# A change to a kernel

A Trainium2 kernel in raw Bass for eight cores. Each change is traced through the code before it is run; then its result is given, and at the end why.

## The inputs

From the reference program:

~~~python
kernel_name = 'mk_perceiver_d2_seqx_r4_91d9c7'
~~~

The reference program's inputs, by name, type and shape, before any split over the cores:

~~~text
x: float32 [4, 64, 1024]
ctx_4096: float32 [4, 1024, 1024]
L0_xattn_x1_scale: float32 [1]
L0_xattn_x1_zp: float32 [1]
L0_xattn_x2_scale: float32 [1]
L0_xattn_x2_zp: float32 [1]
L0_attn_w_qkv: float32 [1536, 1024]
L0_attn_w_o: float32 [1024, 1024]
L0_ffn_weight: float32 [1024, 1024]
L0_ffn_bias: float32 [1024]
L0_ffn_gate_w: float32 [8, 1024]
L0_ffn_in_channel_scale: float32 [8, 1024]
L0_ffn_out_channel_scale: float32 [8, 1024]
L1_xattn_Wq: float32 [1024, 4096]
L1_xattn_Wk: float32 [1024, 512]
L1_xattn_Wv: float32 [1024, 512]
L1_xattn_Wo: float32 [4096, 1024]
L1_attn_w_qkv: float32 [6144, 1024]
L1_attn_w_dense: float32 [1024, 4096]
L1_ffn_gate_qweight: int32 [128, 2752]
L1_ffn_gate_scales: float32 [8, 2752]
L1_ffn_gate_qzeros: int32 [8, 344]
L1_ffn_gate_g_idx: int32 [1024]
L1_ffn_up_qweight: int32 [128, 2752]
L1_ffn_up_scales: float32 [8, 2752]
L1_ffn_up_qzeros: int32 [8, 344]
L1_ffn_up_g_idx: int32 [1024]
L1_ffn_down_qweight: int32 [344, 1024]
L1_ffn_down_scales: float32 [21, 1024]
L1_ffn_down_qzeros: int32 [21, 128]
L1_ffn_down_g_idx: int32 [2752]
~~~

## The kernel

This version passes the check below. Parts that the changes do not touch are left out, as marked.

~~~python
from contextlib import ExitStack
import numpy as np
import concourse.bass as bass
from concourse import mybir
F32 = mybir.dt.float32
BF16 = mybir.dt.bfloat16
I32 = mybir.dt.int32
U8 = mybir.dt.uint8
ALU = mybir.AluOpType
ACT = mybir.ActivationFunctionType
AX = mybir.AxisListType.X
CORES = 8
P = 128
B, S, D = 4, 64, 1024
HALF = D // 2
KT = D // P
# ... lines 17 to 24 left out
KTX = NKX // P + 1
# ... lines 26 to 28 left out
INTER, PACK = 2752, 8
RI = INTER // PACK
RB = [(0, 128), (128, 128), (256, RI - 256)]
IQ = INTER // 4
PIECES = [(0, 512), (512, IQ - 512)]
S3W = IQ + PIECES[1][1]
GROUPS = 8, INTER // 128
ND = 24
NS = 288
SOWN = S // 2
SMALL = 16 * 11
STREAM = [("ctxT0", 1), ("kvx", 4), ("ctx", 4), ("ctxT1", 1), ("q0", 4), ("kv0", 2), ("ctxT2", 1), ("wo0", 4),
# ... lines 41 to 68 left out
def build(nc, a, y_d):
    with ExitStack() as ctx:
        def sb(name, shape, dt):
            return ctx.enter_context(nc.sbuf_tensor(name, shape, dt))
        def sems(names):
            return [ctx.enter_context(nc.semaphore(n)) for n in names.split()]
        V, A, M, G = nc.vector, nc.scalar, nc.tensor, nc.gpsimd
# ... lines 76 to 83 stand in the diff
        own = sb("own", [P, S], F32)
        mask = sb("mask", [P, S], F32)
        st = sb("st", [P, 192], F32)
        ring = sb("ring", [P, NF, CH], F32)
        region_a = sb("region_a", [P, 24576], BF16)
        region_b = sb("region_b", [P, 17920], BF16)
        region_c = sb("region_c", [P, 19200], BF16)
        stage = sb("stage", [P, 3 * NS], F32)
        ps = ctx.enter_context(nc.psum_tensor("ps", [P, 8, 512], F32))
        class Carve:
            def __init__(self, region, at=0):
                self.at, self.region = at // 2, region
            def __call__(self, n, dt=BF16):
                size = n if dt == BF16 else 2 * n
                r = self.region[:, self.at:self.at + size]
                self.at += size
                assert self.at <= self.region.shape[1], self.at * 2
                return r if dt == BF16 else r.bitcast(dt)
# ... lines 102 to 107 left out
        def bank(i, n=1):
            return ps[:, i:i + n, :].rearrange("p b c -> p (b c)")
        def half(h):
            return slice(64 * h, 64 * h + 64)
        w_in = sems(" ".join(f"w_in{i}" for i in range(NF)))
        w_first = sems("w_first0 w_first1")
        split_hi_done, split_lo_done, w_used = sems("split_hi_done split_lo_done w_used")
        const_in, small_in, x_in, pads_set = sems("const_in small_in x_in pads_set")
        dve_step, = sems("dve_step")
# ... lines 117 to 133 left out
        ln_stat, ln_swapped, ln_var, ln_std, ln_rows, x_new = sems("ln_stat ln_swapped ln_var ln_std ln_rows x_new")
        tr_done, tr_act, tr_dve = sems("tr_done tr_act tr_dve")
# ... lines 136 to 151 left out
        def ln_finish(k):
            V.wait_ge(ln_std, k + 1)
            dchain(V.reciprocal(rstd, std))
            V.tensor_scalar(ln[:], x[:], mean_var[:, 0:1], rstd, ALU.subtract, ALU.mult).then_inc(ln_rows, 1)
        TURN_BANKS = ((0, 2), (0, 1), (0, 2), (0, 1), (0, 1), (6, 7))
        def turn_tensor(n):
            for b in range(4):
                ins = M.transpose(bank(TURN_BANKS[n][b // 2])[:, b % 2 * P:(b % 2 + 1) * P], ln[:, b * P:(b + 1) * P], ident[:])
# ... lines 160 to 165 left out
        def turn_scalar(n):
            A.wait_ge(tr_done, 2 * n + 1)
            A.copy(blocks_of(xT[:], 0, 2), turned(bank(TURN_BANKS[n][0]), 2)).then_inc(tr_act, 1)
        def turn_vector(n):
            V.wait_ge(tr_done, 2 * n + 2)
            V.tensor_copy(blocks_of(xT[:], 2, 2), turned(bank(TURN_BANKS[n][1]), 2)).then_inc(tr_dve, 1)
# ... lines 172 to 174 left out
        def xT_of(k):
            return xT[:, k, :]
        par = column(4)
        rcp1, rcp2, ss = column(1), column(1), column(1)
        par_ready, q1_rows, code_act, code_done = sems("par_ready q1_rows code_act code_done")
        ca = Carve(region_a)
        wkv = [ca(KT * D).rearrange("p (k n) -> p k n", k=KT) for _ in range(2)]
        ctxT = [ca(2 * CH).rearrange("p (s k n) -> p s k n", s=2, k=KT) for _ in range(2)]
        cb = Carve(region_b)
        kx = [cb(KVX * NKX).rearrange("p (h c) -> p h c", h=KVX) for _ in range(2)]
        vx = [cb(KTX * KVX * HDX).rearrange("p (t c) -> p t c", t=KTX) for _ in range(2)]
        kv_done, kv_hi, kv_lo = sems("kv_done kv_hi kv_lo")
# ... lines 187 to 195 left out
        def split_hi(name, i, halves=(0, 1)):
# ... lines 197 to 199 left out
            for h in halves:
# ... lines 201 to 205 left out
                A.copy(split_target(name, i)[0][:, c], slot(g)[:, c]).then_inc(split_hi_done, 1)
        def split_lo(name, i, halves=(0, 1)):
            g = split_chunk(name, i)
            hi, lo = split_target(name, i)
            for h in halves:
                V.wait_ge(split_hi_done, SPLIT_AT[g, h])
                c = slice(h * CH // 2, (h + 1) * CH // 2)
                V.tensor_tensor(lo[:, c], slot(g)[:, c], hi[:, c], ALU.subtract).then_inc(split_lo_done, 1)
        def kv_steps(n, ks):
            c, r = n // 4, n % 4
            out = kv_bank(n)
            for k in ks:
                for pi, (a_, w) in enumerate(PAIRS):
                    f, l = k == 0 and pi == 0, k == KT - 1 and pi == 2
# ... lines 220 to 240 left out
        def kv_scalar(n):
            A.wait_ge(kv_done, n + 1)
            A.copy(*kv_target(n, 0)).then_inc(kv_hi, 1)
        def kv_vector(n):
            V.wait_ge(kv_hi, n + 1)
            dst, src = kv_target(n, 1)
            V.tensor_tensor(dst, src, kv_target(n, 0)[0], ALU.subtract).then_inc(kv_lo, 1)
        c1 = Carve(region_c)
# ... lines 249 to 263 left out
        (rot_done, v_ready, qk_turned, q_act, k_act, k_dve, sc_done0, sm_in, sm_exp, probs_ready, pt_done0, pt_act0,
         pt_dve0, av_done0, av_act0, av_dve0) = sems(
# ... lines 266 to 269 left out
        scales0 = c1(2 * D, F32).rearrange("p (a c) -> p a c", a=2)
        gate0 = c1(KT * 8, F32).rearrange("p (k e) -> p k e", k=KT)
        routeT = c1(P, F32)
        route, rt_max, rt_sum = column(8), column(1), column(1)
        (sign_done, xh_done, route_done, route_in, route_exp, route_ready, routeT_done, routeT_ready, scales_done, scaled,
         oscale_kept) = sems("sign_done xh_done route_done route_in route_exp route_ready routeT_done routeT_ready "
                             "scales_done scaled oscale_kept")
        c3 = Carve(region_c)
        qx = [c3(HX * S).rearrange("p (h t) -> p h t", h=HX) for _ in range(2)]
        qrow3 = [c3(HALF, F32) for _ in range(2)]
        krow3 = c3(HALF, F32)
        lat = c3(UNITS * S, F32).rearrange("p (n c) -> p n c", c=S)
        ca5 = Carve(region_a)
        qw = ca5(2 * INTER, I32).rearrange("p (m n) -> p m n", m=2)
        hot = ca5(2 * PACK * P)
        assert ca5.at <= 2 * KT * D
        ca3 = Carve(region_a, ca5.at * 2)
        probx = [ca3(NKX, F32) for _ in range(2)]
        at_hot3 = ca3.at
        pTx = [ca3(KTX * P).rearrange("p (t c) -> p t c", t=KTX) for _ in range(2)]
        orow = [ca3(P, F32) for _ in range(2)]
        ox = ca3(HX * S, F32).rearrange("p (h t) -> p h t", h=HX)
        FFN_C = c3.at * 2 + 2304
        TURN_QX = (0, 1, 5, 1)
        mx, nmax, den, rden = (column(2) for _ in range(4))
        esum = column(4).rearrange("p (u c) -> p u c", u=2)
        mx_lat = column(UNITS)
        (xl_done, qrow_done, trq_done, qx_hi, qx_lo, latkv_done, latv_hi, latv_lo, krow_ready, trk_done, latk_hi,
         latk_lo, lat_done, lat_kept, lat_max, sx_done, mx_step, den_step, nmax_ready, ex_done, px_done, px_hi,
         px_lo, pv_done, o_ready, ot_done, ox_done) = sems(
            "xl_done qrow_done trq_done qx_hi qx_lo latkv_done latv_hi latv_lo krow_ready trk_done latk_hi "
# ... lines 301 to 305 left out
        c4 = Carve(region_b)
        qrow1 = [c4(HALF, F32) for _ in range(2)]
        krow1 = c4(HALF, F32)
        qT1 = [c4(8 * S, F32).rearrange("p (h t) -> p h t", h=8) for _ in range(2)]
        kT1 = c4(KV1 * S, F32).rearrange("p (h t) -> p h t", h=KV1)
        AT_V1 = c4.at * 2
        v1 = c4(KV1 * HD1, F32).rearrange("p (j c) -> p j c", j=KV1)
        prob1 = [c4(4 * S, F32).rearrange("p (i c) -> p i c", i=4) for _ in range(2)]
        pT1 = [c4(2 * P, F32).rearrange("p (i c) -> p i c", i=2) for _ in range(2)]
        att1 = c4(H1 * S, F32).rearrange("p (h t) -> p h t", h=H1)
        (krow1_ready, trk1_done, kT1_ready, v1_ready, qrow1_ready, trq1_done, qT1_ready, sc_done1, sm_in1, sm_exp1,
         probs1, pt_done1, pT1_ready, av_done1, att1_ready) = sems(
            "krow1_ready trk1_done kT1_ready v1_ready qrow1_ready trq1_done qT1_ready sc_done1 sm_in1 sm_exp1 "
            "probs1 pt_done1 pT1_ready av_done1 att1_ready")
        WD_BANK = 4
        cc5 = Carve(region_c, FFN_C)
# ... lines 322 to 329 stand in the diff
        hotT = cc6((2 * PACK + ND) * 32, F32).rearrange("p (c g) -> p c g", g=32)
        szd = cc6(D, F32)
        szd3 = szd.rearrange("p (c j) -> p c j", j=PACK)
        zd = cc6(D // PACK, I32)
        assert cc6.at * 2 <= FFN_C
# ... lines 335 to 346 stand in the diff
        gT, iota = sb("gT", [P, n_tables], I32), sb("iota", [P, 32], F32)
        spread_of, level = sb("spread_of", [P, 96], F32), column(4)
        gTf, gTn = column(n_tables), column(n_tables)
# ... lines 350 to 357 stand in the diff
        DOWN_ITEMS = [(e + 2 * b, rb) for e in range(2) for rb in range(3) for b in range(4)]
# ... lines 359 to 365 stand in the diff
            return ring[:, g, o:o + 1024]
        def w_pair(i):
            return w_slot(i).rearrange("p (h n) -> p h n", h=2)
        def w_four(i):
            w = PIECES[1][1]
            return w_slot(i)[:, 0:4 * w].rearrange("p (b i n) -> p b i n", b=2, i=2)
        POOL_FIRST = 12
# ... lines 373 to 379 stand in the diff
            return 6 if VEC_NO[i] % 2 == 0 else 0
        def pools_below(i):
            return sum(k < i for k in POOL_UNITS)
        def vecs_below(i):
            return i - pools_below(i)
        def made(eng, i):
            if i in POOL_NO:
                eng.wait_ge(weight_pool, POOL_NO[i] + 1)
# ... lines 388 to 394 stand in the diff
                (q0, w), code = PIECES[q // 2], (codes[m] if j % 2 else qw[:, m, :]).bitcast(U8)
                if q < 2:
# ... lines 397 to 403 stand in the diff
            if i < NP and i % 3 == 2:
                return pair[:, :, 0:2 * PIECES[1][1]].rearrange("p b (i n) -> p b i n", i=2)
            return pair if i < NP else pair[0:RB[DOWN_ITEMS[i - NP][1]][1]]
        def pool_rows(i):
            return P if i < NP else RB[DOWN_ITEMS[i - NP][1]][1]
        def group_rows(m):
            return slice(64 * m, 64 * m + GROUPS[0])
        def gu_bank(m, q):
            return bank(((4, 5), (2, 3))[m][q])
        def tile(c):
            return slice(SOWN * c, SOWN * (c + 1))
        def down_tile(u):
            j, rb = DOWN_ITEMS[u]
            return 3 * j + rb, RB[rb][1], j % 2 * 3 + rb, j // 2
# ... lines 418 to 428 left out
        def _(sp):
# ... lines 430 to 437 left out
            for g, h in FIRST_HALVES:
                c = slice(h * CH // 2, (h + 1) * CH // 2)
                sp.dma_start(slot(g)[:, c], a["stream"][g][:, c]).then_inc(w_in[g] if h else w_first[g], 16)
            sp.dma_start(x[:], a["x"]).then_inc(x_in, 16)
            for dst, src in ((ident[:], "ident"), (swap[:], "swap"), (par, "small")):
                sp.dma_start(dst, a[src]).then_inc(const_in, 16)
            for g in range(2, FIRST["q0"]):
                load(g)
            for dst, src in ((mask[:], "mask"), (rope.rearrange("p a c -> p (a c)"), "rope"), (blockmask, "blockmask"),
# ... lines 447 to 449 left out
                sp.dma_start(dst, a[src]).then_inc(small_in, 16)
            for g in range(FIRST["q0"], FIRST["k1"] + NF):
# ... lines 452 to 456 left out
            for dst, src in ((szd[0:32], a["s_d"]), (zd[0:32], a["z_d"])):
                sp.dma_start(dst, src).then_inc(ffn_in, 16)
# ... lines 459 to 461 left out
            for dst, src in ((qd[:, 0:2], a["qd"][0:256].rearrange("(r p) n -> p r n", p=P)),
                             (qd[0:RI - 256, 2], a["qd"][256:RI])):
                sp.dma_start(dst, src).then_inc(qd_in, 16)
# ... lines 465 to 468 left out
        def _(_g):
# ... lines 470 to 472 left out
            G.tensor_copy(identh[:], ident[:]).then_inc(identh_set, 1)
# ... lines 474 to 483 left out
            for i, (src, c, n) in enumerate(parts):
# ... lines 485 to 491 left out
                dst = (s3_all if src == "s3_gu" else s3d)[:, c:c + n]
                d = int(src == "s3_d")
                second, third = level[:, d:d + 1], level[:, 2 + d:3 + d]
                step(G.tensor_scalar(dst, f, second, None, ALU.mult))
                step(G.tensor_tensor(rest, f, dst, ALU.subtract))
                step(G.tensor_scalar(dst, rest, third, None, ALU.mult))
                step(G.tensor_tensor(rest, rest, dst, ALU.subtract))
                step(G.tensor_scalar(dst, rest, 1.0, None, ALU.mult))
            G.engine_nop().then_inc(s3_set, 1)
            for n, i in enumerate(POOL_UNITS):
                if i < NW:
                    G.wait_ge(w_used, USE_NO[LAST + i // 2])
                elif i - NW < NP:
                    G.wait_ge(gu_used, i - NW + 1)
                G.wait_ge(code_kept, n + 1)
                G.wait_ge(scale_kept, n + 1)
                rows = pool_rows(i)
                G.tensor_tensor(w_slot(i)[0:rows], code_sb[n % 2][0:rows], scale_sb[n % 2][0:rows], ALU.mult
                                ).then_inc(weight_pool, 1)
        @block.tensor
        def _(_m):
            for k in range(KT):
                M.wait_ge(split_lo_done, SPLIT_AT[FIRST["kvx"] + k // 2, k % 2])
                for n in range(4):
                    ins = kv_steps(n, (k,))
                    if k == KT - 1:
# ... lines 518 to 593 left out
            M.transpose(bank(0)[0:8, 0:P], route, ident[:]).then_inc(routeT_done, 1)
# ... lines 595 to 647 left out
            M.wait_ge(xl_done, 1)
# ... lines 649 to 675 left out
            def turn_out(n):
# ... lines 677 to 679 left out
                M.transpose(out_block, orow[n % 2], ident[:]).then_inc(ot_done, 1)
# ... lines 681 to 686 left out
            for n in range(UNITS):
# ... lines 688 to 701 left out
                for kt in range(KTX):
                    rows = 64 if kt == KTX - 1 else P
                    for pi, (a_, w) in enumerate(PAIRS):
                        ins = M.matmul(pv_block, pTx[a_][0:rows, kt, :], vx[w][0:rows, kt, (n // 4) * P:(n // 4 + 1) * P],
# ... lines 706 to 718 left out
            for i in range(4):
                ins = M.transpose(bank(5)[:, i * P:(i + 1) * P], krow1[:, i * P:(i + 1) * P], ident[:])
# ... lines 721 to 730 left out
            def queries1(b, c0, n):
                for c in range(c0, c0 + n):
                    landed(M, FIRST["q1"] + 4 * b + c)
                    natural_chunk("q1", 4 * b + c, 2, lambda k: xT_of(k % KT), bank(2 + b % 2), c == 0, c == 3)
                    for i in tables_after(4 * b + c):
                        turn_tables(i)
            def turn_queries1(b):
# ... lines 738 to 741 left out
                for i in range(4):
                    ins = M.transpose(bank(5)[:, i * P:(i + 1) * P], qrow1[b % 2][:, i * P:(i + 1) * P], ident[:])
# ... lines 744 to 751 left out
            def turn_probs1(b):
                M.wait_ge(probs1, b + 1)
                for i in range(2):
                    ins = M.transpose(bank(6 + b % 2)[:, 256 + i * P:256 + (i + 1) * P],
                                      prob1[b % 2][:, 2 * i:2 * i + 2, :].rearrange("p h c -> p (h c)"), ident[:])
# ... lines 757 to 789 left out
            def expand(i):
                if i in POOL_NO:
                    if POOL_NO[i] >= 1:
                        M.wait_ge(scale_kept, POOL_NO[i])
                    if i == GATE_FREE:
                        M.wait_ge(sil_done, 2)
                elif VEC_NO[i] >= 2:
                    M.wait_ge(weight_vec, VEC_NO[i] - 1)
                b = expand_bank(i)
                if i < NP:
                    j, m, q = UNIT_ITEMS[i]
                    table = slice((m * PACK + j) * P, (m * PACK + j + 1) * P)
                    for part in range(2 if q == 2 else 1):
                        w = PIECES[q // 2][1]
                        c0 = (PIECES[1][0] if q == 2 else 0) + part * w
                        for h in range(2):
                            r = slice(64 * (q % 2) + 32 * h, 64 * (q % 2) + 32 * h + 3 * GROUPS[0])
                            ins = M.matmul(bank(b + h)[:, part * w:(part + 1) * w], hot[r, table], s3[r, m, c0:c0 + w],
                                           start=True, stop=True, skip_group_check=True)
                else:
                    t, rows, _, _ = down_tile(i - NP)
                    for h in range(2):
# ... lines 812 to 818 stand in the diff
            dense(7, 1)
            M.wait_ge(hot_act, HOT_TURNS)
            M.wait_ge(s3_set, 1)
            M.wait_ge(att1_ready, 8)
            for c in range(8, 16):
                dense(c, 1)
                for i in range(2 * (c - 8), 2 * (c - 7)):
                    expand(i)
# ... lines 827 to 830 left out
            for j in range(PACK):
# ... lines 832 to 835 left out
                if j % 4 == 3:
                    ins.then_inc(xj_done, 1)
            for i in range(NW - 2, NW):
                expand(i)
            M.wait_ge(xj_act, 1)
            M.wait_ge(xj_dve, 1)
            M.wait_ge(rows_set, 1)
            for m in range(2):
                for j in range(PACK):
# ... lines 845 to 851 stand in the diff
                M.wait_ge(zeros_set, 3)
                for c in range(4):
                    M.matmul(gu_bank(m, q)[tile(c), 0:w], xs_sb[group_rows(m), :],
# ... lines 855 to 863 stand in the diff
                if q == 1:
                    made(M, t - 1)
                made(M, t)
                if t == 2:
                    M.wait_ge(xs_ready, 2)
                if t == NP // 2 + 1:
                    M.wait_ge(scale_kept, pools_below(GATE_FREE))
                if t % 24 in (13, 17):
                    zero_products(m, q - 1)
                for c in range(4):
                    w = w_four(t)[:, c % 2, c // 2] if q == 2 else w_pair(t - 1 + c // 2)[:, c % 2]
# ... lines 875 to 893 stand in the diff
                M.matmul(down_block[tile(c)], own[:, tile(c // 2)], x[:, c % 2 * 256:(c % 2 + 1) * 256],
                         start=True, stop=False, skip_group_check=True)
            for u in range(ND):
                t, rows, n, c = down_tile(u)
                ins = M.matmul(hs_block, hotT[0:rows, 2 * PACK + t, :], hT[0:rows, n, tile(c)],
                               start=(u == 0), stop=(u == ND - 1), skip_group_check=True)
# ... lines 900 to 908 stand in the diff
                             w_slot(NP + u)[0:rows, d * 256:(d + 1) * 256], start=False, stop=False, skip_group_check=True)
            M.wait_ge(hs_ready, 1)
            for d in range(4):
                ins = M.matmul(down_block[tile(d)], hs_sb[0:32, :], szd[0:32, d * 256:(d + 1) * 256],
                               start=False, stop=True, skip_group_check=True)
            ins.then_inc(y_done, 1)
        @block.scalar
        def _(_a):
# ... lines 917 to 941 left out
            for h in range(2):
                A.copy(vblk[half(h), :, h * HD0:(h + 1) * HD0],
# ... lines 944 to 946 left out
            A.copy(qT0, bank(0)).then_inc(q_act, 1)
# ... lines 948 to 959 left out
            A.copy(pT0[:, 0:4, :], bank(0).rearrange("p (i c) -> p i c", i=4)).then_inc(pt_act0, 1)
            A.wait_ge(av_done0, 1)
            A.copy(xT[:, 0:4, :], bank(2)[:, 0:256].rearrange("p (j c) -> p j c", j=4)).then_inc(av_act0, 1)
# ... lines 963 to 970 left out
            A.copy(oscale, bank(2)).then_inc(oscale_kept, 1)
            turn_scalar(3)
            kv_scalar(13)
            ln_root(3)
            turn_scalar(4)
# ... lines 976 to 982 stand in the diff
                    A.wait_ge(trq_done, b - 1)
                A.copy(qrow3[b % 2], bank(2 + b % 2)).then_inc(qrow_done, 1)
            def queries_hi(b):
                A.wait_ge(trq_done, b + 1)
                A.copy(blocks_of(qx[0][:, 8 * b:8 * b + 8, :], 0, 4), turned(bank(TURN_QX[b]), 4)).then_inc(qx_hi, 1)
            def latents_kept(h):
                A.wait_ge(lat_done, h + 1)
                A.copy(lat[:, 8 * h:8 * h + 8, :], bank(4).rearrange("p (n c) -> p n c", c=S)).then_inc(lat_kept, 1)
            query_rows(0)
            A.wait_ge(latkv_done, 1)
            A.copy(vx[0][0:S, KTX - 1, :], bank(4)[0:S]).then_inc(latv_hi, 1)
            A.copy(krow3[64:128], bank(4)[64:128]).then_inc(krow_ready, 1)
# ... lines 995 to 998 left out
            A.copy(kx[0][:, :, C:NKX], bank(5)[:, 0:KVX * S].rearrange("p (h c) -> p h c", h=KVX)).then_inc(latk_hi, 1)
# ... lines 1000 to 1006 left out
            def out_columns(n):
                A.wait_ge(ot_done, n + 1)
                A.copy(ox[:, 2 * n:2 * n + 2, :], out_block.rearrange("p (h t) -> p h t", h=2)).then_inc(ox_done, 1)
# ... lines 1010 to 1019 left out
            for n in range(UNITS):
                for q in range(3):
                    A.wait_ge(px_done, 3 * n + q + 1)
                    k = 1 if q == 2 else 4
                    rows = 64 if q == 2 else P
                    if q == 2 and n >= 1:
                        out_columns(n - 1)
                    A.copy(pTx[0][0:rows, 4 * q:4 * q + k, :], key_block(q).rearrange("p (k c) -> p k c", k=k)
# ... lines 1028 to 1034 left out
            A.copy(krow1, bank(0)).then_inc(krow1_ready, 1)
            A.wait_ge(w_used, used("v1", 4))
            for o in range(2):
                A.copy(v1[half(o), 0:4, :], bank(1)[half(0)].rearrange("p (i c) -> p i c", i=4)).then_inc(v1_ready, 1)
            A.wait_ge(trk1_done, 1)
            A.copy(blocks_of(kT1, 0, 4), turned(bank(5), 4)).then_inc(kT1_ready, 1)
            def query_rows1(b):
                A.wait_ge(w_used, used("q1", 4 * b + 4))
                A.copy(qrow1[b % 2], bank(2 + b % 2)).then_inc(qrow1_ready, 1)
            def tables_kept(c):
                for i in tables_after(c):
                    A.wait_ge(hot_done, i + 1)
                    A.copy(hot_target(i), bank(HOT_BANK)).then_inc(hot_act, 1)
            def query_columns1(b):
                A.wait_ge(trq1_done, b + 1)
                A.copy(blocks_of(qT1[b % 2], 0, 4), turned(bank(5), 4)).then_inc(qT1_ready, 1)
            query_rows1(0)
            query_columns1(0)
            for b in range(4):
# ... lines 1054 to 1062 left out
                A.copy(pT1[b % 2], bank(6 + b % 2)[:, 256:512].rearrange("p (i c) -> p i c", i=2)).then_inc(pT1_ready, 1)
# ... lines 1064 to 1066 left out
                for o in range(2):
                    heads = att1[:, 8 * b:8 * b + 8, :].rearrange("p (i o e) t -> p o i (e t)", o=2, e=2)[:, o]
                    A.copy(heads, bank(o)[:, 0:256].rearrange("p (i c) -> p i c", i=2)).then_inc(att1_ready, 1)
            def keep_codes(i):
                n = POOL_NO[i]
                A.wait_ge(unpacked, unpackings(i))
                if n >= 2:
                    A.wait_ge(weight_pool, n - 1)
# ... lines 1075 to 1081 stand in the diff
                keep_scale(i)
            ln_root(5)
            A.wait_ge(xj_done, 1)
            A.copy(xT[:, 0:4, 0:SOWN], bank(4)[:, 0:P].rearrange("p (j t) -> p j t", j=4)).then_inc(xj_act, 1)
            A.activation(mx_lat[:, 0:1], mx_lat[:, 0:1], ACT.Silu)
            for i in POOL_UNITS[2:]:
                if i == GATE_FREE:
                    for q, (q0, w) in enumerate(PIECES):
                        A.wait_ge(gu_used, NP // 2 - 1 + q)
                        A.activation(sil[:, q0:q0 + w], gu_bank(0, q)[:, 0:w], ACT.Silu).then_inc(sil_done, 1)
                if i == min(k for k in POOL_UNITS if k >= NP + EARLY):
                    A.wait_ge(ht_done, 1)
                    A.copy(hT[:, 0:4, :], bank(2).rearrange("p (n c) -> p n c", n=4)).then_inc(ht_act, 1)
# ... lines 1095 to 1097 left out
            A.copy(ln[:, 0:256], down_block).then_inc(y_ready, 1)
        @block.vector
        def _(_v):
# ... lines 1101 to 1108 left out
            V.tensor_tensor(ss, par[:, 0:1], par[:, 2:3], ALU.mult).then_inc(par_ready, 1)
# ... lines 1110 to 1116 left out
            dchain(V.tensor_scalar(ln[:], ln[:], rcp1, par[:, 1:2], ALU.mult, ALU.add))
            dchain(V.tensor_scalar(ln[:], ln[:], 0.0, 255.0, ALU.max, ALU.min))
            dchain(V.tensor_scalar(ln[:], ln[:], MAGIC, -MAGIC, ALU.add, ALU.add))
            V.tensor_scalar(ln[:], ln[:], par[:, 1:2], None, ALU.subtract).then_inc(q1_rows, 1)
            def context_codes(c):
# ... lines 1122 to 1124 left out
                V.tensor_scalar(w, w, -MAGIC, par[:, 3:4], ALU.add, ALU.subtract).then_inc(code_done, 1)
# ... lines 1126 to 1134 left out
            V.scalar_tensor_tensor(out=x[:], in0=bank(1), scalar=ss, in1=x[:], op0=ALU.mult, op1=ALU.add
# ... lines 1136 to 1144 left out
            def rotated(src, dst, rot, n, out, repeats):
                src, dst, rot = (t.rearrange("p (h c) -> p h c", c=HD0) for t in (src, dst, rot))
                f = HD0 // 2
                p = src.shape[0]
                dchain.mark(V.tensor_tensor(dst, src, rope[0:p, 0:1, :].to_broadcast([p, n, HD0]), ALU.mult))
                dchain.mark(V.tensor_tensor(rot[:, :, 0:f], src[:, :, f:HD0], rope[0:p, 1:2, 0:f].to_broadcast([p, n, f]),
                                            ALU.mult))
                dchain(V.tensor_tensor(rot[:, :, f:HD0], src[:, :, 0:f], rope[0:p, 1:2, f:HD0].to_broadcast([p, n, f]),
                                       ALU.mult))
                V.tensor_tensor(out.rearrange("p (h r c) -> p h r c", h=n, r=repeats),
                                dst.unsqueeze(2).to_broadcast([p, n, repeats, HD0]),
# ... lines 1156 to 1161 left out
            for lo, hi, n_groups in ((0, 2 * PACK, GROUPS[0]), (2 * PACK, n_tables, GROUPS[1])):
                g, below = gTf[:, lo:hi], gTn[:, lo:hi]
                dchain(V.tensor_scalar(below, g, 0.0, float(n_groups), ALU.is_lt, ALU.mult))
                dchain(V.tensor_tensor(g, g, below, ALU.add))
                dchain(V.tensor_scalar(g, g, 0.0, float(n_groups - 1), ALU.max, ALU.min))
            V.wait_ge(w_used, used("q0", 4))
# ... lines 1168 to 1172 left out
            for i in range(4):
                V.tensor_scalar(kblk[:, 4:8, i, :], bank(4)[:, 0:256].rearrange("p (j c) -> p j c", j=4),
                                blockmask[:, i:i + 1], None, ALU.mult).then_inc(k_dve, 1)
            kv_vector(7)
            def softmax(scores, prob, n, scale, done, arrived, exp_sem, ready, count):
                m, t = sm_max[:, 0:n], sm_sum[:, 0:n]
                V.wait_ge(done, count)
                dchain(V.scalar_tensor_tensor(out=prob, in0=scores.rearrange("p (h c) -> p h c", c=S), scalar=scale,
                                              in1=mask[:].unsqueeze(1).to_broadcast([P, n, S]), op0=ALU.mult, op1=ALU.add))
                dchain(V.tensor_reduce(m, prob, AX, ALU.max))
                V.tensor_tensor(prob, prob, m.unsqueeze(2).to_broadcast([P, n, S]), ALU.subtract).then_inc(arrived, 1)
# ... lines 1184 to 1186 left out
                V.tensor_tensor(prob, prob, t.unsqueeze(2).to_broadcast([P, n, S]), ALU.mult).then_inc(ready, 1)
# ... lines 1188 to 1193 left out
            V.tensor_copy(xT[:, 4:8, :], bank(3)[:, 0:256].rearrange("p (j c) -> p j c", j=4)).then_inc(av_dve0, 1)
            def sign_chunk(c):
# ... lines 1196 to 1200 left out
                V.scalar_tensor_tensor(out=slot(g), in0=slot(g), scalar=0.0, in1=sign_less, op0=ALU.is_gt, op1=ALU.subtract
# ... lines 1202 to 1219 left out
            V.tensor_scalar(route, bank(1)[:, 0:8], rt_max, None, ALU.subtract).then_inc(route_in, 1)
# ... lines 1221 to 1223 left out
            V.tensor_scalar(route, route, rt_sum, None, ALU.mult).then_inc(route_ready, 1)
# ... lines 1225 to 1229 left out
            V.tensor_tensor(ln[:], ln[:], bank(1), ALU.mult).then_inc(scaled, 1)
# ... lines 1231 to 1234 left out
            dchain(V.tensor_tensor(oscale, bank(3), oscale, ALU.mult))
            V.tensor_tensor(x[:], x[:], oscale, ALU.add).then_inc(x_new, 1)
            V.wait_ge(x_new, 3)
            ln_stats(3)
            ln_moments(3)
            ln_finish(3)
            kv_vector(13)
# ... lines 1242 to 1248 stand in the diff
                V.tensor_tensor(q[1], turned(bank(TURN_QX[b]), 4), q[0], ALU.subtract).then_inc(qx_lo, 1)
            V.wait_ge(latv_hi, 1)
            V.tensor_tensor(vx[1][0:S, KTX - 1, :], bank(4)[0:S], vx[0][0:S, KTX - 1, :], ALU.subtract).then_inc(latv_lo, 1)
            kv_vector(15)
            queries_lo(0)
            V.wait_ge(latk_hi, 1)
            V.tensor_tensor(kx[1][:, :, C:NKX], bank(5)[:, 0:KVX * S].rearrange("p (h c) -> p h c", h=KVX),
                            kx[0][:, :, C:NKX], ALU.subtract).then_inc(latk_lo, 1)
# ... lines 1257 to 1264 left out
            def negated(n):
                s = n % 2
                V.wait_ge(mx_step, n + 1)
                V.tensor_scalar(nmax[:, s:s + 1], mx[:, s:s + 1], mx_lat[:, n:n + 1], -SCX, ALU.max, ALU.mult
# ... lines 1269 to 1279 left out
            for n in range(UNITS):
                s = n % 2
                for q in range(3):
                    V.wait_ge(px_hi, 3 * n + q + 1)
                    k = 1 if q == 2 else 4
                    rows = 64 if q == 2 else P
                    V.tensor_tensor(pTx[1][0:rows, 4 * q:4 * q + k, :], key_block(q).rearrange("p (k c) -> p k c", k=k),
                                    pTx[0][0:rows, 4 * q:4 * q + k, :], ALU.subtract).then_inc(px_lo, 1)
# ... lines 1288 to 1295 left out
                V.tensor_scalar(orow[s], pv_block, rden[:, s:s + 1], None, ALU.mult).then_inc(o_ready, 1)
# ... lines 1297 to 1307 left out
            def zero_points(src, dst, rows, n):
                V.wait_ge(ffn_in, 96)
                z = codes[0][rows, 0:n]
                for j in range(PACK):
                    dchain(V.tensor_scalar(z, src[rows, 0:n], 4 * j, 15, ALU.logical_shift_right, ALU.bitwise_and))
                    s = dst[rows, j * RI:(j + 1) * RI] if dst is sz else dst[rows, :, j]
                    dchain(V.scalar_tensor_tensor(out=s, in0=z, scalar=1.0, in1=s, op0=ALU.add, op1=ALU.mult))
# ... lines 1315 to 1318 left out
            for b in range(4):
# ... lines 1320 to 1324 left out
                elif b < 3:
                    zero_points(zc, sz, group_rows(b - 1), RI)
                else:
                    zero_points(zd, szd3, slice(0, 32), D // PACK)
            V.wait_ge(hot_done, HOT_TURNS)
            V.wait_ge(qw_in, 16)
            for m in range(2):
                V.tensor_scalar(codes[m], qw[:, m, :], 4, 0x0F0F0F0F, ALU.logical_shift_right, ALU.bitwise_and
                                ).then_inc(unpacked, 1)
# ... lines 1334 to 1350 stand in the diff
                if i < NW:
# ... lines 1352 to 1358 stand in the diff
            def make(n):
                for i in range(done[0], done[0] + n):
                    weights_of(i)
                done[0] += n
            make(NW - 4)
            residual(5, bank(WD_BANK), used("wd1", 16))
# ... lines 1365 to 1368 left out
            V.wait_ge(xj_done, 2)
            V.tensor_copy(xT[:, 4:8, 0:SOWN], bank(5)[:, 0:P].rearrange("p (j t) -> p j t", j=4)).then_inc(xj_dve, 1)
            make(NW - done[0])
            V.wait_ge(xs_done, 1)
            for m in range(2):
                V.tensor_scalar(xs_sb[group_rows(m)], xs_block[group_rows(m)], -1.0, None, ALU.mult
                                ).then_inc(xs_ready, 1)
            make(NP - done[0] + EARLY)
# ... lines 1377 to 1383 stand in the diff
            V.wait_ge(hs_done, 1)
            V.tensor_scalar(hs_sb[0:32], hs_block, -1.0, None, ALU.mult).then_inc(hs_ready, 1)
            make(NI - done[0])
def permuted(w):
    g, n = w.shape
    return np.ascontiguousarray(w.reshape(g, n // PACK, PACK).transpose(0, 2, 1).reshape(g, n))
def rows_of(w, rows):
    out = np.zeros((rows, w.shape[1]), w.dtype)
# ... lines 1392 to 1400 left out
def gate_up_bands(s):
    (_, w0), (q1, w1) = PIECES
    first, second = ([s[:, c * IQ + q0:c * IQ + q0 + w] for c in range(4)] for q0, w in ((0, w0), (q1, w1)))
    return bands(32, [[first[0], second[0], second[2]], [first[1], second[1], second[3]], [first[2]], [first[3]]])
def stream_of(f, b):
# ... lines 1406 to 1408 left out
    def blocks(w):
        return [c for i in range(w.shape[1] // D) for c in natural(w[:, i * D:(i + 1) * D])]
    context = f["ctx_4096"][b]
    turned = context.T.reshape(KT, P, 4, 256).transpose(2, 1, 0, 3).reshape(4, P, CH)
# ... lines 1413 to 1415 left out
    parts = {
        "kvx": natural(np.concatenate([f["L1_xattn_Wk"], f["L1_xattn_Wv"]], 1)),
        "ctx": natural(context),
        "q0": natural(w0[:, 0:D]), "kv0": natural(w0[:, D:], 4), "wo0": natural(f["L0_attn_w_o"].T),
# ... lines 1420 to 1425 left out
    return np.ascontiguousarray(np.stack([c for name, _ in STREAM for c in parts[name]]))
def halves(rows):
    return np.ascontiguousarray(rows.reshape(S, 2, HALF).transpose(1, 0, 2).reshape(P, HALF))
def shared_of(f):
# ... lines 1430 to 1434 left out
    rows, keys = np.arange(P), np.arange(S)
# ... lines 1436 to 1439 left out
    return {
        "ident": np.eye(P, dtype=np.float32),
        "swap": np.eye(P, dtype=np.float32)[(rows + S) % P],
        "small": c(np.broadcast_to(np.concatenate([f["L0_xattn_x1_scale"], f["L0_xattn_x1_zp"],
                                                   f["L0_xattn_x2_scale"], f["L0_xattn_x2_zp"]]), (P, 4))),
        "mask": np.where(keys[None, :] <= (rows % S)[:, None], 0.0, -3.0e38).astype(np.float32),
        "rope": c(np.concatenate([rope, rope], 0)),
        "blockmask": (rows[:, None] // HD0 == np.arange(4)[None, :]).astype(np.float32),
        "bias": halves(np.broadcast_to(f["L0_ffn_bias"], (S, D))),
        "scales0": c(np.stack([f["L0_ffn_in_channel_scale"], f["L0_ffn_out_channel_scale"]], 1)),
        "gate0": c(f["L0_ffn_gate_w"].T.reshape(KT, P, 8).transpose(1, 0, 2).reshape(P, KT * 8)),
# ... lines 1451 to 1455 left out
        "level": np.stack([part >= k for k in (1, 2) for part in (rows % 32 // 8, rows % 64 // 21)], 1).astype(np.float32),
# ... lines 1457 to 1460 left out
def inputs_of_cores(inputs):
# ... lines 1462 to 1466 left out
    shared |= {"s_d": rows_of(s, 32), "s3_d": bands(64, [[s[:, 0:HALF]], [s[:, HALF:D]]]),
               "z_d": rows_of(f["L1_ffn_down_qzeros"], 32), "qd": c(f["L1_ffn_down_qweight"])}
    own = []
    for h in range(2):
        mine = SOWN * h + np.arange(SOWN)
        own.append({"own": np.eye(P, dtype=np.float32)[:, np.concatenate([mine, S + mine])].copy()})
    return [shared | batches[core // 2] | own[core % 2] for core in range(CORES)]
def kernel(**inputs):
# ... lines 1475 to 1485 left out
    return np.ascontiguousarray(parts.transpose(0, 1, 3, 2, 4)).reshape(B, S, D)
~~~

## The check

Each version is built for the chip and then run in the instruction-level simulator with its race detector on. The run must end, and the outputs must be finite and agree with the reference within bounds. A version can fail by a data race, a semaphore race, a deadlock, NaN or inf, wrong values, a read of memory that it has not written, or a refusal by the build. The simulator fills memory that was never written with NaN and refuses most reads of bytes that still belong to an earlier tile. The race detector takes semaphore waits and drains, with what follows from them, as order. Queue order serves between TensorE's matmuls and transposes, except in the row-tile case below; on another engine it does not order a compute instruction's write after an earlier compute instruction's read, whatever the distance. It also counts as data races, when nothing orders them, two engines on one PSUM bank and 32-partition quadrant, reads included; two matmuls from different row tiles of one tiling mode into one bank and quadrant; and two Pool instructions in which different Q7 cores both read or both write the same 16 partitions, the cores being counted from each operand's start partition. A wait on an engine's compute instruction covers its earlier compute instructions. Most reads of SBUF or PSUM bytes last written under another tensor's name are refused, padding included.

## Change 1, to the kernel above

~~~diff
--- before.py
+++ after.py
@@ -76,8 +76,8 @@
         x = sb("x", [P, HALF], F32)
         ln = sb("ln", [P, HALF], F32)
         xT = sb("xT", [P, KT, S], F32)
-        xTh = sb("xT_hi", [P, KT, S], BF16)
-        xTl = sb("xT_lo", [P, KT, S], BF16)
+        xT_split = sb("xT_split", [P, 2, KT, S], BF16)
+        xTh, xTl = xT_split[:, 0], xT_split[:, 1]
         ident = sb("ident", [P, P], F32)
         identh = sb("ident_bf16", [P, P], BF16)
         swap = sb("swap", [P, P], F32)
@@ -322,8 +322,9 @@
         s3 = cc5(2 * S3W).rearrange("p (m n) -> p m n", m=2)
         hotd = cc5(ND * P)
         s3d = cc5(HALF)
+        scale_c = cc5(D, F32)
+        at_zc = cc5.at * 2
         zc = cc5(RI, I32)
-        scale_c = cc5(D, F32)
         ca6, cc6 = Carve(region_a, ca5.at * 2), Carve(region_c)
         codes = [ca6(INTER, I32) for _ in range(2)]
         sz = cc6(INTER, F32)
@@ -335,12 +336,12 @@
         cb6 = Carve(region_b)
         qd = cb6(3 * D, I32).rearrange("p (r n) -> p r n", r=3)
         assert cb6.at * 2 <= AT_V1
-        hrow, sil = cb6(IQ, F32), cb6(IQ, F32)
-        hT = cb6(6 * P, F32).rearrange("p (n c) -> p n c", c=P)
+        sil = cb6(IQ, F32)
         xs_sb, hs_sb = cb6(SOWN, F32), cb6(SOWN, F32)
-        codes_d = [cb6(D, I32) for _ in range(2)]
+        codes_d = [cb6(D, I32) for _ in range(3)]
         scale_sb = [scale_c, cb6(D, F32)]
-        code_sb = [cb6(D), stage.bitcast(BF16)[:, 0:D]]
+        code_sb = [xT_split.rearrange("p w k t -> p (w k t)"), Carve(region_c, at_zc)(D)]
+        hT = stage[:, 0:6 * P].rearrange("p (n c) -> p n c", c=P)
         s_in_f, s_rest = [stage[:, i * NS:(i + 1) * NS] for i in range(2)], stage[:, 2 * NS:3 * NS]
         n_tables = 2 * PACK + ND
         hot3 = Carve(region_a, at_hot3 * 2)(n_tables * P)
@@ -350,8 +351,8 @@
         qw_in, qd_in, part_in_a, part_in_b, part_step, ffn_in = sems("qw_in qd_in part_in_a part_in_b part_step ffn_in")
         identh_set, hot3_set, hot_done, hot_act, s3_set, zeros_set, rows_set = sems(
             "identh_set hot3_set hot_done hot_act s3_set zeros_set rows_set")
-        xj_done, xj_act, xj_dve, xs_done, xs_ready, scale_spread, code_kept, scale_kept, weight_vec, weight_pool, unpacked, gu_used = sems(
-            "xj_done xj_act xj_dve xs_done xs_ready scale_spread code_kept scale_kept weight_vec weight_pool unpacked gu_used")
+        xj_done, xj_act, xj_dve, xs_done, xs_ready, spread_vec, spread_pool, code_kept, scale_kept, weight_vec, weight_pool, unpacked, gu_used = sems(
+            "xj_done xj_act xj_dve xs_done xs_ready spread_vec spread_pool code_kept scale_kept weight_vec weight_pool unpacked gu_used")
         sil_done, h_done, ht_done, ht_act, ht_dve, hs_done, hs_ready, y_done, y_ready, out_done = sems(
             "sil_done h_done ht_done ht_act ht_dve hs_done hs_ready y_done y_ready out_done")
         UNIT_ITEMS = [(e + 2 * b, m, q) for m in range(2) for e in range(2) for b in range(4) for q in range(3)]
@@ -359,7 +360,7 @@
         NP, NI = len(UNIT_ITEMS), len(UNIT_ITEMS) + ND
         NW = 2 * NF
         xs_block, down_block, hs_block = bank(5)[:, 256:256 + SOWN], bank(3)[:, 256:512], bank(2)[0:32, 0:SOWN]
-        LEAD, EARLY = 3, 5
+        LEAD, EARLY = 3, 4
         LAST = CHUNKS - NF
         def w_slot(i):
             g, o = (LAST + i % NW // 2) % NF, i % 2 * 1024
@@ -373,7 +374,7 @@
         POOL_UNITS = [i for i in range(POOL_FIRST, NI - 3) if i % 3 == 0]
         POOL_NO = {i: n for n, i in enumerate(POOL_UNITS)}
         VEC_NO = {i: n for n, i in enumerate(i for i in range(NI) if i not in POOL_NO)}
-        GATE_FREE = 39
+        GATE_FREE = 42
         def expand_bank(i):
             if i in POOL_NO:
                 return 2 if i < GATE_FREE else 4
@@ -388,7 +389,7 @@
             else:
                 eng.wait_ge(weight_vec, VEC_NO[i] + 1)
         def unpackings(i):
-            return 2 * UNIT_ITEMS[i][1] + 2 if i < NP else 4 + (i - NP) // 4 + 1
+            return 2 * UNIT_ITEMS[i][1] + 2 if i < NP else 2 * DOWN_ITEMS[i - NP][1] + 6
         def operands(i):
             if i < NP:
                 j, m, q = UNIT_ITEMS[i]
@@ -397,7 +398,7 @@
                     return w_pair(i), code.rearrange("p (c n e) -> p c n e", c=4, e=4)[:, 2 * q:2 * q + 2, q0:q0 + w, j // 2]
                 return w_four(i), code.rearrange("p (i b n e) -> p b i n e", i=2, b=2, e=4)[:, :, :, q0:q0 + w, j // 2]
             j, rb = DOWN_ITEMS[i - NP]
-            code = codes_d[(i - NP) // 4 % 2][0:RB[rb][1]].bitcast(U8)
+            code = (codes_d[rb] if j % 2 else qd[:, rb, :])[0:RB[rb][1]].bitcast(U8)
             return w_pair(i)[0:RB[rb][1]], code.rearrange("p (h n e) -> p h n e", h=2, e=4)[:, :, :, j // 2]
         def scale_of(i):
             pair = ps[:, expand_bank(i):expand_bank(i) + 2, :]
@@ -812,7 +813,7 @@
                         r = slice(64 * h, 64 * h + 3 * GROUPS[1])
                         ins = M.matmul(bank(b + h)[0:rows, :], hotd[r, t * P:t * P + rows], s3d[r, :], start=True, stop=True,
                                        skip_group_check=True)
-                ins.then_inc(scale_spread, 1)
+                ins.then_inc(spread_pool if i in POOL_NO else spread_vec, 1)
             def keep_warm(out, n):
                 for _ in range(n):
                     M.matmul(out, identh[:], hot[:, 0:out.shape[1]], start=True, stop=True, skip_group_check=True)
@@ -845,7 +846,18 @@
                     ins = M.matmul(xs_block[group_rows(m)], hotT[:, m * PACK + j, 0:8], xT[:, j, 0:SOWN],
                                    start=(j == 0), stop=(j == PACK - 1), skip_group_check=True)
             ins.then_inc(xs_done, 1)
-            expanded = NW
+            POOL_AHEAD = 3
+            vec_next, pool_next = [NW], [next(i for i in POOL_UNITS if i >= NW)]
+            def expand_below(limit):
+                while vec_next[0] < min(limit, NI) or pool_next[0] < min(limit + POOL_AHEAD, NI - 3):
+                    if vec_next[0] in POOL_NO:
+                        vec_next[0] += 1
+                    elif pool_next[0] < min(limit, vec_next[0]) + POOL_AHEAD and pool_next[0] < NI - 3:
+                        expand(pool_next[0])
+                        pool_next[0] += 3
+                    else:
+                        expand(vec_next[0])
+                        vec_next[0] += 1
             def zero_products(m, q):
                 q0, w = PIECES[q]
                 M.wait_ge(xs_ready, 2)
@@ -855,9 +867,7 @@
                              sz[group_rows(m), c * IQ + q0:c * IQ + q0 + w], start=False, stop=False,
                              skip_group_check=True)
             for t in range(NP):
-                while expanded < min(NP + EARLY, max(NW + 2 + 3 * t // 4, t + LEAD)):
-                    expand(expanded)
-                    expanded += 1
+                expand_below(min(NP + EARLY, max(NW + 2 + 3 * t // 4, t + LEAD)))
                 j, m, q = UNIT_ITEMS[t]
                 if q == 0:
                     continue
@@ -875,19 +885,15 @@
                     ins = M.matmul(gu_bank(m, q - 1)[tile(c), 0:w.shape[1]], xT[:, j, 0:SOWN], w, start=(j == 0),
                                    stop=(j == PACK - 1), skip_group_check=True)
                 ins.then_inc(gu_used, 3 - q)
-            for i in range(expanded, NP + EARLY):
-                expand(i)
+            expand_below(NP + EARLY)
             for n in range(6):
                 jl, (r0, rows) = n // 3, RB[n % 3]
                 end = jl * RI + r0 + rows
                 M.wait_ge(h_done, 2 if n >= 4 or end > PIECES[1][0] else 1)
-                ins = M.transpose(bank(2 + n // 4)[0:rows, n % 4 * P:(n % 4 + 1) * P], hrow[:, end - rows:end], ident[:])
+                ins = M.transpose(bank(2 + n // 4)[0:rows, n % 4 * P:(n % 4 + 1) * P], sil[:, end - rows:end], ident[:])
                 if n in (3, 5):
                     ins.then_inc(ht_done, 1)
-            expanded = NP + EARLY
-            for i in range(expanded, expanded + 2):
-                expand(i)
-            expanded += 2
+            expand_below(NP + EARLY + 2)
             M.wait_ge(ht_act, 1)
             M.wait_ge(ht_dve, 1)
             for c in range(4):
@@ -900,9 +906,7 @@
             ins.then_inc(hs_done, 1)
             for u in range(ND):
                 _, rows, n, c = down_tile(u)
-                while expanded < min(NI, NP + max(EARLY + 2 + 3 * u // 4, u + LEAD)):
-                    expand(expanded)
-                    expanded += 1
+                expand_below(NP + max(EARLY + 2 + 3 * u // 4, u + LEAD))
                 made(M, NP + u)
                 for d in range(4):
                     M.matmul(down_block[tile(d)], hT[0:rows, n, tile(c)],
@@ -976,7 +980,7 @@
             kv_scalar(14)
             A.wait_ge(tr_dve, 5)
             A.wait_ge(tr_act, 5)
-            A.copy(xTh[:], xT[:]).then_inc(xh_done, 1)
+            A.copy(xTh, xT[:]).then_inc(xh_done, 1)
             def query_rows(b):
                 A.wait_ge(w_used, used("wq", 4 * b + 4))
                 if b >= 2:
@@ -1075,7 +1079,7 @@
                 A.copy(code_sb[n % 2][0:pool_rows(i)].rearrange("p (b n) -> p b n", b=2), operands(i)[1]).then_inc(code_kept, 1)
             def keep_scale(i):
                 n = POOL_NO[i]
-                A.wait_ge(scale_spread, i + 1)
+                A.wait_ge(spread_pool, n + 1)
                 A.copy(scale_sb[n % 2][0:pool_rows(i)].rearrange("p (b n) -> p b n", b=2), scale_of(i)).then_inc(scale_kept, 1)
             for i in POOL_UNITS[0:2]:
                 keep_codes(i)
@@ -1242,7 +1246,7 @@
             turn_vector(4)
             kv_vector(14)
             V.wait_ge(xh_done, 1)
-            V.tensor_tensor(xTl[:], xT[:], xTh[:], ALU.subtract).then_inc(xl_done, 1)
+            V.tensor_tensor(xTl, xT[:], xTh, ALU.subtract).then_inc(xl_done, 1)
             def queries_lo(b):
                 V.wait_ge(qx_hi, b + 1)
                 q = [blocks_of(qx[w][:, 8 * b:8 * b + 8, :], 0, 4) for w in range(2)]
@@ -1334,17 +1338,18 @@
                 V.wait_ge(unpacked, 2 * m + 1)
                 V.tensor_scalar(qw[:, m, :], qw[:, m, :], 0, 0x0F0F0F0F, ALU.logical_shift_right, ALU.bitwise_and
                                 ).then_inc(unpacked, 1)
+            DOWN_UNPACKINGS = [20, 24, 28, 32, 36, 40]
+            def unpack_down(k):
+                if k == 0:
+                    V.wait_ge(qd_in, 32)
+                V.wait_ge(unpacked, 4 + k)
+                r = slice(0, RB[k // 2][1])
+                dst, shift = (qd[r, k // 2, :], 0) if k % 2 else (codes_d[k // 2][r], 4)
+                V.tensor_scalar(dst, qd[r, k // 2, :], shift, 0x0F0F0F0F, ALU.logical_shift_right, ALU.bitwise_and
+                                ).then_inc(unpacked, 1)
             def weights_of(i):
-                u = i - NP
-                if u == 0:
-                    V.wait_ge(qd_in, 32)
-                if u >= 0 and u % 4 == 0:
-                    (j, rb), buf = DOWN_ITEMS[u], codes_d[u // 4 % 2]
-                    if u >= 8:
-                        V.wait_ge(weight_vec, vecs_below(i - 4))
-                        V.wait_ge(code_kept, pools_below(i - 4))
-                    V.tensor_scalar(buf[0:RB[rb][1]], qd[0:RB[rb][1], rb, :], 4 * (j % 2), 0x0F0F0F0F,
-                                    ALU.logical_shift_right, ALU.bitwise_and).then_inc(unpacked, 1)
+                if i in DOWN_UNPACKINGS:
+                    unpack_down(DOWN_UNPACKINGS.index(i))
                 if i in POOL_NO:
                     return
                 V.wait_ge(unpacked, unpackings(i))
@@ -1352,7 +1357,7 @@
                     V.wait_ge(w_used, USE_NO[LAST + i // 2])
                 elif i - NW < NP:
                     V.wait_ge(gu_used, i - NW + 1)
-                V.wait_ge(scale_spread, i + 1)
+                V.wait_ge(spread_vec, VEC_NO[i] + 1)
                 out, code = operands(i)
                 V.tensor_tensor(out, code, scale_of(i), ALU.mult).then_inc(weight_vec, 1)
             done = [0]
@@ -1377,7 +1382,7 @@
             for q, (q0, w) in enumerate(PIECES):
                 V.wait_ge(sil_done, q + 1)
                 V.wait_ge(gu_used, NP - 1 + q)
-                V.tensor_tensor(hrow[:, q0:q0 + w], sil[:, q0:q0 + w], gu_bank(1, q)[:, 0:w], ALU.mult).then_inc(h_done, 1)
+                V.tensor_tensor(sil[:, q0:q0 + w], sil[:, q0:q0 + w], gu_bank(1, q)[:, 0:w], ALU.mult).then_inc(h_done, 1)
             V.wait_ge(ht_done, 2)
             V.tensor_copy(hT[:, 4:6, :], bank(3)[:, 0:2 * P].rearrange("p (n c) -> p n c", n=2)).then_inc(ht_dve, 1)
             make(2)
~~~

### Trace

1. The hunks in order:
   - `xTh`/`xTl` become views of one tensor `xT_split`.
   - `scale_c` moves ahead of `zc`, and `at_zc` is recorded.
   - In `region_b`, `hrow` goes, `codes_d` has three buffers, and `hT` moves to `stage`. `code_sb` moves to `xT_split` and to the `zc` bytes.
   - `scale_spread` splits into `spread_vec`/`spread_pool`. `EARLY` goes 5→4 and `GATE_FREE` 39→42.
   - `unpackings` and `operands` change for down units.
   - `expand_below` replaces the sequential expansion, running Pool units up to 3 ahead.
   - The transposes read `sil`, and `keep_scale` waits on `spread_pool`.
   - `unpack_down` works at units 20..40, partly in place in `qd`; the `sil` product is in place.

2. `xT_split` holds 2·8·64 = 1024 bf16, exactly `code_sb`'s D. The views are [P, KT, S] as before. Their readers belong to the cross attention. The first Scalar write, `keep_codes(12)`, follows the layer-1 attention copies, which wait on later TensorE work. Pool reads and writes SBUF only, starting at partition 0.

3. `region_c` space: taking UNITS = 16 and HX = 32 from the slices, `FFN_C` is 20736. Adding `s3` 3456, `hotd` 6144, `s3d` 1024 and `scale_c` 4096 gives `at_zc` = 35456. `zc` ends at 36832 and `code_sb[1]` at 37504, under 38400.

4. Can `code_sb[1]` overwrite `zc` before its last read? `zc` is read by `zero_points(zc, sz, ...)` at b = 1, 2 on Vector. `keep_codes(15)` waits `unpacked` ≥ 2, and those increments come later in Vector's program. A wait on an engine's compute instruction covers its earlier compute instructions, so this is ordered.

5. `region_b` now: `qd` 0..12288, `sil` ..15040, `xs_sb`/`hs_sb` ..15296, `codes_d` ..27584, `scale_sb[1]` ..31680. The layer-1 tenants, with HD1 = 128, KV1 = 8, H1 = 32: `v1` 12288..16384, `prob1` ..18432, `pT1` ..20480, `att1` ..28672. So `scale_sb[1]` now overlaps `att1` at 27584..28672 (heads 27 to 31); the old placement at 29312 did not.

6. Can `keep_scale(15)` write there while dense work still reads `att1`? It waits `spread_pool` ≥ 2, posted by `expand(15)`. The loop `for c in range(8, 16)` runs `dense(c, 1)` and then expands 2(c−8) and 2(c−8)+1, so `expand(15)` follows `dense(15, 1)`. The Trainium skill's TensorE page says matmuls start and complete in program order, so all `att1` reads are finished. `codes_d` is first written at unit 20, after `residual(5, ...)` waited for the sixteenth dense chunk. Closed.

7. `hT` in `stage` needs 768 of 864 floats. The previous user is Pool's work on `s_in_f` and `s_rest`, before `s3_set`. TensorE waits `s3_set` long before it posts `ht_done`, on which both `hT` writers wait.

8. Unpacking: even k writes `codes_d[k//2]` with shift 4, odd k masks `qd` in place, and `V.wait_ge(unpacked, 4 + k)` separates them. Odd j uses `codes_d`, even j uses `qd`, matching the old shift 4·(j%2). For rb, `unpackings` = 2·rb+6 is 6, 8, 10, counting two per rb above the first 4. Units 24 and 36 are Pool units, yet the unpack stands before the `return`. Nothing rewrites these buffers, so the removed reuse waits have no object. The wait on `qd_in` moves from unit 48 to unit 20; the lines before SP's `qd` load are left out.

9. Counting: with NF = 9 (ten 8 KiB slots leave too little for the other tensors), NW = 18. `POOL_UNITS` is 12, 15, ..., 66. Units 0..17 expand in order. At t = 0 the limit is 20: `vec_next` skips 18 to 19, Pool 18 expands, then 21 < min(20, 19)+3. `expand(21)` waits `scale_kept` 3, for which Scalar needs `weight_pool` 1 (unit 12) and spread 18, both independent of t. Then vec 19 expands.

10. Middle: at t = 24 the limit is 38, so 39 < 41 expands once `vec_next` passes 36. At t = 25 `M.wait_ge(scale_kept, 10)` covers 12..39, so banks 2 and 3 are drained before the up matmuls. `expand(42)` needs limit 40, t = 27, and waits `sil_done` 2. Scalar's waits 23 and 24 on `gu_used` were met by t = 22 and 23, and its keep of 39 has its spread from t = 24. Banks 4 and 5 are free by then.

11. Could running ahead block TensorE on itself? `expand(i)` for Pool needs the previous keep, hence the weights of unit i−9, hence `gu_used` ≥ i−26. With i ≤ 22+3t//4 that is at most 3t//4−4, already posted.

12. End: at t = 43 the limit is 52 and Pool 54 expands, waiting `scale_kept` 14 (through 51). Scalar stops for `ht_done` only before keeping 54, so 51 is kept. After the transposes, `expand_below(54)` issues vec 52 and 53 only, since 57 < 57 fails. They need `weight_vec` 37 and 38, within Vector's 52 units. At u = 2 the limit is 55 and 57 waits for 54, which Scalar keeps after `ht_act`'s copy. Unit 71 expands at u = 21, and the loop ends at `vec_next` 72.

13. Pool unit 66 reuses the slot of unit 48 with no `gu_used` wait. It now expands at u = 13, after the u = 0 matmuls in queue, and Pool waits its `scale_kept`. Ordered by completion of the spread.

14. In-place `sil`: input and output coincide exactly. The transposes with end ≤ 512 wait `h_done` 1 and the later ones 2; n = 3 ends at 472. Banks 2 and 3 are released by the same waits. `spread_vec`, `spread_pool` and `unpacked` each have one incrementing engine.

15. No printed line leads to a failure. The riskiest new access is `scale_sb[1]` over the tail of `att1`, closed by `expand(15)` standing after `dense(15, 1)`. What stays open is the unseen condition on the `qd` load. The forecast is a pass.

Verdict before the run: it passes the check (chance of passing: 81 in 100).

### Result

The version passed the check.

## Why change 1 passed

A near version failed with a data race:

~~~text
PsumBankConflict: PSUM bank conflict (core 0): DVE READ(ps) and the earlier PE WRITE(ps) both use PSUM bank 0, partitions 0-31, and nothing orders them: the earlier instruction is PE instruction #2076 and engine DVE is only synchronized with PE instructions through #2073.
Prior Instruction I-2874 :  PE Matmult out=[dt.float32@ps_set+176:[[4096, 128], [1, 176]]] in=[dt.bfloat16@region_c_set+11056:[[19200, 24], [1, 176]], dt.bfloat16@region_a_set+11904:[[24576, 24], [1, 128]]] start_tensor_calc=True stop_tensor_calc=True tile_size=(32, 128) tile_position=(0, 0) 
[cut]
~~~

From that version to this one:

~~~diff
--- before.py
+++ after.py
@@ -352,6 +352,6 @@
         identh_set, hot3_set, hot_done, hot_act, s3_set, zeros_set, rows_set = sems(
             "identh_set hot3_set hot_done hot_act s3_set zeros_set rows_set")
-        xj_done, xj_act, xj_dve, xs_done, xs_ready, scale_spread, code_kept, scale_kept, weight_vec, weight_pool, unpacked, gu_used = sems(
-            "xj_done xj_act xj_dve xs_done xs_ready scale_spread code_kept scale_kept weight_vec weight_pool unpacked gu_used")
+        xj_done, xj_act, xj_dve, xs_done, xs_ready, spread_vec, spread_pool, code_kept, scale_kept, weight_vec, weight_pool, unpacked, gu_used = sems(
+            "xj_done xj_act xj_dve xs_done xs_ready spread_vec spread_pool code_kept scale_kept weight_vec weight_pool unpacked gu_used")
         sil_done, h_done, ht_done, ht_act, ht_dve, hs_done, hs_ready, y_done, y_ready, out_done = sems(
             "sil_done h_done ht_done ht_act ht_dve hs_done hs_ready y_done y_ready out_done")
@@ -814,5 +814,5 @@
                         ins = M.matmul(bank(b + h)[0:rows, :], hotd[r, t * P:t * P + rows], s3d[r, :], start=True, stop=True,
                                        skip_group_check=True)
-                ins.then_inc(scale_spread, 1)
+                ins.then_inc(spread_pool if i in POOL_NO else spread_vec, 1)
             def keep_warm(out, n):
                 for _ in range(n):
@@ -1080,5 +1080,5 @@
             def keep_scale(i):
                 n = POOL_NO[i]
-                A.wait_ge(scale_spread, i + 1)
+                A.wait_ge(spread_pool, n + 1)
                 A.copy(scale_sb[n % 2][0:pool_rows(i)].rearrange("p (b n) -> p b n", b=2), scale_of(i)).then_inc(scale_kept, 1)
             for i in POOL_UNITS[0:2]:
@@ -1358,5 +1358,5 @@
                 elif i - NW < NP:
                     V.wait_ge(gu_used, i - NW + 1)
-                V.wait_ge(scale_spread, i + 1)
+                V.wait_ge(spread_vec, VEC_NO[i] + 1)
                 out, code = operands(i)
                 V.tensor_tensor(out, code, scale_of(i), ALU.mult).then_inc(weight_vec, 1)
~~~

The fragile place is the run-ahead in `expand_below`: TensorE now issues Pool units before lower Vector units, e.g. 21 before 19. A single counter `scale_spread` with a wait for `i + 1` is right only if units expand in index order. Here each list stays in its own order, so `ins.then_inc(spread_pool if i in POOL_NO else spread_vec, 1)` with `V.wait_ge(spread_vec, VEC_NO[i] + 1)` and `A.wait_ge(spread_pool, n + 1)` counts exactly the wanted expansion.

The near version has the reordered expansion but the one counter. Vector's wait for `i + 1` is then met by expansions of later Pool units, while the wanted TensorE matmuls are still to come. The message shows that: DVE reads bank 0, DVE is synchronized with PE only through #2073, and the earlier write by #2076 is unordered. Its output, 176 columns from column 176 of bank 0 with `tile_size=(32, 128)`, is the second part of a q = 2 unit in a Vector bank. Its operand at `region_a_set+11904` lies 896 elements past the end of `qw` (11008), which is table 7 of `hot`: m = 0, j = 7, so unit 23. With NW = 18 the order there is 24, 22, 23, so the count of 24 that Vector awaits for unit 23 is reached before unit 23 expands. The Trainium skill's PSUM page has the deciding hardware rule: two engines on one bank and quadrant must be ordered by a semaphore. The counting fault itself follows from the code.

The trace in hindsight. The forecast was right, but the decisive point gets only one clause: step 14's single incrementing engine per semaphore. The old counter had that too. What matters is that each list expands in index order; steps 9 to 12 trace that order without tying it to the waits. False: step 10 has unit 39 expand at t = 24. With the trace's NW = 18 the limit at t = 23 is already 37, `vec_next` skips 36 to 37, and 39 < 40, so 39 expands at t = 23; the wait at t = 25 still covers it, and the conclusion stands. Step 9 guessed NF = 9 and so NW = 18; step 5 guessed HD1, KV1 and H1; the `qd` load order in steps 8 and 15 rested on left-out lines, and the pass settles that for the simulator.

To carry over. When instructions that share one completion counter are issued in a new order, check that every wait's count still means the particular instruction wanted; here one counter per consumer, each in its own order, kept that true.
